# A change to a kernel

A Trainium2 kernel in raw Bass. Each change is traced through the code before it is run; then its result is given, and at the end why.

## The kernel

This version passes the check below. Parts that the changes do not touch are left out, as marked.

~~~python
import math
from contextlib import ExitStack
import numpy as np
import concourse.bass as bass
import concourse.mybir as mybir
F32 = mybir.dt.float32
BF16 = mybir.dt.bfloat16
F16 = mybir.dt.float16
I32 = mybir.dt.int32
ALU = mybir.AluOpType
ACT = mybir.ActivationFunctionType
X = mybir.AxisListType.X
P = 128
# ... lines 14 to 22 left out
EP = 125
ET = E // EP
PAIRS = NB * NB
G = 4
T = -(-(E // P + PAIRS + (G - 1) * NB) // (4 * G)) * (4 * G)
NG = T // G
# ... lines 29 to 38 left out
SW = H + 1
SPB = 10
HOT = 3
CAP = 60.0
class Chain:
    def __init__(self, engine, sem, base=0):
        self.engine, self.sem, self.base, self.n = engine, sem, base, 0
# ... lines 46 to 51 left out
def sort_edges(nc, mem, io):
# ... lines 53 to 59 left out
    with ExitStack() as ctx:
        def sb(name, shape, dt):
            return ctx.enter_context(nc.sbuf_tensor(name, shape, dt))
        def ps(name, shape, dt=F32):
            return ctx.enter_context(nc.psum_tensor(name, shape, dt))
# ... lines 65 to 68 left out
        key = sb("key", [EP, ET], F16)
# ... lines 70 to 94 left out
        before = sb("before", [NB, 1], F32)
        base = sb("base", [NB, NB], F32)
        earlier = sb("earlier", [NB, NB], F32)
# ... lines 98 to 120 left out
        with nc.Block() as block:
# ... lines 122 to 181 left out
            def _(dve):
# ... lines 183 to 197 left out
                ch.step(v.tensor_copy(key[:], keyf[:]))
# ... lines 199 to 201 left out
                ch.step(v.tensor_tensor(turn[:], turn[:], sine, ALU.subtract))
# ... lines 203 to 227 left out
                ch.step(v.tensor_tensor(earlier[:], run[:, :, 0], cnt[:, :, 0], ALU.subtract))
                ch.step(v.tensor_tensor(tot[:], run[:, :, ET - 1], earlier[:], ALU.subtract))
# ... lines 230 to 240 left out
                ch.step(v.tensor_tensor(before[:], before[:], rows[:], ALU.subtract))
# ... lines 242 to 248 left out
                ch.step(v.tensor_tensor(base[:], ends[:], tiles[:], ALU.subtract))
                ch.step(v.scalar_tensor_tensor(base[:], base[:], float(P), earlier[:], ALU.mult, ALU.subtract))
                ch.step(v.tensor_tensor(flat_r, flat_r, flat_c, ALU.subtract))
# ... lines 252 to 288 left out
        turned = [ps(f"turned{b}", [NB, RT, P], BF16) for b in range(2)]
        keys = [ps(f"keys{b}", [EP, 2, 512]) for b in range(2)]
        start = [ps(f"start{b}", [EP, RT, NB]) for b in range(2)]
        ea = io["edge_attr_40"].rearrange("(p t) f -> p t f", p=EP)
        with nc.Block() as block:
# ... lines 294 to 327 left out
            def _(pe):
                with pe.Fori(0, RSTEPS // 2) as i:
                    for b in range(2):
# ... lines 331 to 334 left out
                        for j in range(RT):
                            last = nc.tensor.matmul(keys[b][:, j // 4, (j % 4) * EP:(j % 4 + 1) * EP],
# ... lines 337 to 346 left out
            def _(dve):
                v = nc.vector
                dve.wait_ge(s_zero, 1)
                def hots(n, slot, first):
# ... lines 351 to 355 left out
                    v.tensor_copy(keyp[:, b], key[:, cols]).then_inc(s_hot, 1)
                    v.tensor_tensor(ohb[:, b], sblk[:, cols].unsqueeze(2).to_broadcast([EP, RT, NB]), iota,
                                    ALU.is_equal).then_inc(s_hot, 1)
                def ranks(n, slot, first):
# ... lines 360 to 367 left out
                    for j in range(RT):
                        ch.note(v.scalar_tensor_tensor(
                            same[:, j], keys[b][:, j // 4, (j % 4) * EP:(j % 4 + 1) * EP],
# ... lines 371 to 385 left out
def constants(nc, mem):
    with nc.sbuf_tensor("diff", [P, P], F32) as diff, nc.semaphore("s_diff") as s_diff, \
            nc.semaphore("s_made") as s_made, nc.Block() as block:
        @block.gpsimd
        def _(pool):
            nc.gpsimd.iota(diff[:], [[1, P]], base=0, channel_multiplier=-1,
# ... lines 392 to 396 left out
        def _(dve):
            dve.wait_ge(s_diff, 2)
            for name in ("ident_bf", "ident_hf", "ident"):
                nc.vector.tensor_scalar(mem[name][:], diff[:], 0.0, None, ALU.is_equal).then_inc(s_made, 1)
            nc.vector.tensor_scalar(mem["upper"][:], diff[:], 0.0, None, ALU.is_gt).then_inc(s_made, 1)
            nc.vector.tensor_scalar(mem["lower"][:], diff[:], 0.0, None, ALU.is_lt).then_inc(s_made, 1)
            nc.vector.tensor_scalar(mem["apart"][:], diff[:], 0.0, -BIG, ALU.not_equal, ALU.mult).then_inc(s_made, 1)
            dve.wait_ge(s_made, 6)
def tile_tables(nc, mem):
# ... lines 406 to 408 left out
    with ExitStack() as ctx:
# ... lines 410 to 418 left out
        bank = sb("bank", [1, T])
# ... lines 420 to 427 left out
        with nc.Block() as block:
# ... lines 429 to 433 left out
            def _(dve):
# ... lines 435 to 447 left out
                ch.step(v.tensor_scalar(mem["last"][:], groups[:], 1.0, None, ALU.subtract))
# ... lines 449 to 452 left out
                ch.step(v.tensor_tensor(entry[:], pair, spare[:], ALU.subtract))
# ... lines 454 to 461 left out
                ch.note(v.tensor_scalar(sums_at[:], dblk[:], float(SPB), float(512 - SPB * SW), ALU.is_ge, ALU.mult))
                ch.step(v.tensor_scalar(bank[:], dblk[:], float(2 * SPB), float(512 - SPB * SW),
                                        ALU.is_ge, ALU.mult))
                ch.step(v.tensor_tensor(sums_at[:], sums_at[:], bank[:], ALU.add))
                ch.step(v.scalar_tensor_tensor(sums_at[:], dblk[:], float(SW), sums_at[:], ALU.mult, ALU.add))
                ch.step(v.tensor_copy(mem["spot"][:], sums_at[:]))
def adjacency(nc, mem):
    SLOTS = 4
    with ExitStack() as ctx:
        room = Room(nc, ctx, "a_")
# ... lines 472 to 477 left out
        ptr = [room.ps(f"ptr{b}", [P, G, 2, P], BF16) for b in range(2)]
        sums = [room.ps(f"sums{b}", [P, G, 2 * P]) for b in range(2)]
# ... lines 480 to 491 left out
        with nc.Block() as block:
# ... lines 493 to 506 left out
            def _(act):
                def widen(n, b, first):
                    act.wait_ge(s_hs, n + 1)
                    if past(n, 2):
# ... lines 511 to 524 left out
            def _(pe):
                def turn(n, b, first):
                    pe.wait_ge(s_hot, n + 1)
                    if past(n, 2):
# ... lines 529 to 533 left out
                def products(n, b, first):
                    pe.wait_ge(s_wide, n + 1)
                    if past(n, 2):
                        pe.wait_ge(s_acc, G * (n - 1))
                    for j in range(G):
                        nc.tensor.matmul(sums[b % 2][:, j, 0:P], turned[:, b, j, 2], hd[:, b, j], start=True, stop=True)
                        last = nc.tensor.matmul(sums[b % 2][:, j, P:2 * P], hs_wide[:, b % 2, j],
                                                hd_weighted[:, b % 2, j], start=True, stop=True)
                    last.then_inc(s_sums, 1)
                in_turns(pe, [(turn, 0), (products, 0)], SLOTS)
            @block.vector
            def _(dve):
# ... lines 546 to 557 left out
                def weighted(n, b, first):
                    dve.wait_ge(s_hd, n + 1)
                    if past(n, 2):
                        dve.wait_ge(s_sums, n - 1)
                    v.tensor_tensor(hd_weighted[:, b % 2], hd[:, b], column(b, W), ALU.mult).then_inc(s_hot, 1)
                def add_up(j):
                    def stage(n, b, first):
# ... lines 565 to 568 left out
                        if j > 0 or past(n, 1):
                            dve.wait_ge(s_acc, n * G + j)
                        slot = b * G + j
                        v.scalar_tensor_tensor(acc[:, slot], acc[:, (slot - 1) % (SLOTS * G)],
                                               mem["keep"][:, bass.ds(n * G + j, 1)], sums[b % 2][:, j],
# ... lines 574 to 596 left out
class Room:
# ... lines 598 to 602 left out
    def ps(self, name, shape, dt=F32):
        return self.ctx.enter_context(self.nc.psum_tensor(self.prefix + name, shape, dt))
# ... lines 605 to 610 left out
def in_turns(engine, stages, slots=2, count=NG):
# ... lines 612 to 627 left out
def laps(engine, stages, slots=12, count=NG):
    most = max(lag for _, lag in stages)
    assert most < slots and count % slots == 0
    def turn(n, slot, lap):
        for stage, lag in stages:
            if isinstance(n, int):
                if 0 <= n - lag < count:
                    stage(n - lag, (n - lag) % slots, (n - lag) // slots)
            else:
                stage(n - lag, (slot - lag) % slots, lap if slot >= lag else lap - 1)
    start = -(-(most + slots) // slots)
    for n in range(slots * start):
        turn(n, n % slots, None)
    with engine.Fori(start, count // slots) as i:
        for b in range(slots):
            turn(slots * i + b, b, i)
    for n in range(count, count + most):
        turn(n, n % slots, None)
def loaded(n, slot, each, slots):
    return each * (n // slots) + each if isinstance(n, int) else (each // slots) * (n - slot) + each
def past(n, count):
    return not isinstance(n, int) or n >= count
# ... lines 650 to 665 left out
def norm(nc, dve, ch, sc, out, x, g=None, b=None):
# ... lines 667 to 672 left out
    ch.step(v.tensor_tensor(out, x, per_node(sc.mean[:], H), ALU.subtract))
# ... lines 674 to 692 left out
def in_thirds(v, ch, table, row, at, x, rest):
# ... lines 694 to 696 left out
    ch.step(v.tensor_tensor(rest, x, parts[0], ALU.subtract))
    ch.step(v.tensor_copy(parts[1], rest))
    ch.step(v.tensor_tensor(parts[2], rest, parts[1], ALU.subtract))
# ... lines 700 to 712 left out
def start_nodes(nc, mem, io):
    for name, shape, dt in (("h", [P, NB, H], F32), ("x", [P, NB, H], F32), ("mult", [P, NB], F32),
                            ("logm", [P, NB], F32), ("sums", [P, NB, SW], F32),
                            ("rows", [P, 2 + 2 * LAYERS, H], F32),
                            ("nothing", [1, P], F32), ("zeros", [1, SPB * SW], F32)):
# ... lines 718 to 723 left out
    with ExitStack() as ctx:
        room = Room(nc, ctx, "i_")
# ... lines 726 to 735 left out
        banks = [room.ps(f"bank{b}", [P, 512]) for b in range(2)]
        ej = room.ps("ej", [P, 2, 512])
# ... lines 738 to 795 left out
                v.tensor_scalar(clipped[:], mem["mult"][:], 1.0, None, ALU.max).then_inc(s_clip, 1)
                dve.wait_ge(s_x, 32)
                ch.note(v.tensor_tensor(gd[:, :, 0:H], mem["x"][:], per_node(mem["mult"][:], H), ALU.mult))
                ch.note(v.tensor_copy(gd[:, :, 80], mem["mult"][:]))
# ... lines 800 to 807 left out
def places(nc, pe, mem, n):
# ... lines 809 to 812 left out
    both = values[0]
# ... lines 814 to 816 left out
    if not isinstance(n, int):
        for j in range(G):
            for base in mem["table_d_at"]:
                pe.to_reg(at[j] * 2 + base)
        for base in mem["table_s_at"]:
            pe.to_reg(s * 2 + base)
    return at
def spots(nc, mem, n):
    _, values = nc.values_load_multi_w_load_instructions(
        mem["spot"][0:1, bass.ds(n * G, G)], engines=[nc.tensor.engine], min_val=0, max_val=3 * 512 - SW,
        skip_runtime_bounds_check_because="tile_tables works them out from blocks below NB")
    return values
def gather(nc, out, hot, table, at, w):
    for k in range(3):
        last = nc.tensor.matmul(out, hot, table[k][:, bass.ds(at, w)], start=(k == 0), stop=(k == 2))
    return last
def zero_sums(nc, mem, sums):
    for c in range(3):
        last = nc.tensor.matmul(sums[:, c, 0:SPB * SW], mem["nothing"][:], mem["zeros"][:], start=True, stop=False,
                                skip_group_check=True)
    return last
def add_sums(nc, sums, at, hot, msg):
    flat = sums[:].rearrange("p c w -> p (c w)")
    return nc.tensor.matmul(flat[:, bass.ds(at, SW)], hot, msg, start=False, stop=False, skip_group_check=True)
def read_sums(nc, v, ch, mem, sums):
    for c in range(3):
        n = min(SPB, NB - c * SPB)
        ch.step(v.tensor_copy(mem["sums"][:, c * SPB:c * SPB + n], sums[:, c, 0:n * SW].rearrange(
            "p (c w) -> p c w", w=SW)))
def gate_pass(nc, mem, io):
    SLOTS = 4
    with ExitStack() as ctx:
        room = Room(nc, ctx, "g_")
        rec = room.sb("rec", [P, SLOTS, G * RW])
        hot = room.sb("hot", [P, SLOTS, G, HOT, P], BF16)
        eaT = room.sb("eaT", [RBF, 2, G * P])
        act_t = room.sb("act_t", [H + 1, 2, G * P])
        msg3 = room.sb("msg3", [P, 2, 3, G, SW], BF16)
        rest = room.sb("rest", [P, G, SW])
        msg = room.sb("msg", [P, 2, G, SW])
# ... lines 857 to 863 left out
        parts = room.sb("parts", [P, SW, NG])
# ... lines 865 to 870 left out
        eat = room.ps("eat", [RBF, G * P])
        zp = room.ps("zp", [H, G * P])
        got = [room.ps(f"got{b}", [P, G, 113]) for b in range(2)]
        gate = [room.ps(f"gate{b}", [P, 512]) for b in range(2)]
        sums = [room.ps(f"sums{b}", [P, 512]) for b in range(2)]
# ... lines 876 to 879 left out
        with nc.Block() as block:
            @block.sync
            def _(sp):
                def load(n, b, first):
# ... lines 884 to 889 left out
                    sp.dma_start(hot[:, b].rearrange("p g k c -> p (g k c)"),
# ... lines 891 to 897 left out
            def _(act):
                def copy_attributes(n, b, first):
                    act.wait_ge(s_eat, n + 1)
                    if past(n, 2):
                        act.wait_ge(s_z, n - 1)
                    nc.scalar.copy(eaT[:, b % 2], eat[:]).then_inc(s_eac, 1)
                def silu(n, b, first):
                    act.wait_ge(s_z, n + 1)
                    if past(n, 2):
                        act.wait_ge(s_gate, n - 1)
                    nc.scalar.activation(act_t[0:H, b % 2], zp[:], ACT.Silu, bias=f1b[:, 0:1]).then_inc(s_silu, 1)
                def keep_sums(n, b, first):
                    act.wait_ge(s_agg, n + 1)
                    nc.scalar.copy(parts[:, :, bass.ds(n, 1)].rearrange("p w o -> p (w o)"),
                                   sums[b % 2][:, 0:SW]).then_inc(s_part, 1)
                act.wait_ge(s_w, 64)
                act.wait_ge(s_one, 1)
                in_turns(act, [(copy_attributes, 0), (keep_sums, 4), (silu, 0)], SLOTS)
            @block.tensor
            def _(pe):
# ... lines 918 to 920 left out
                def turn_attributes(n, b, first):
                    pe.wait_ge(s_in[b], loaded(n, b, 32, SLOTS))
                    if past(n, 1):
# ... lines 924 to 929 left out
                def gathers(n, b, first):
                    if past(n, 2):
                        pe.wait_ge(s_msg, n - 1)
                    for j in range(G):
                        gather(nc, got[b % 2][:, j, 0:81], hot[:, b, j, 0], mem["table_d"], at[j], 81)
                        last = gather(nc, got[b % 2][:, j, 81:113], hot[:, b, j, 1], mem["table_s"], at[G], GD)
                    last.then_inc(s_got, 1)
                def filters(n, b, first):
                    pe.wait_ge(s_eac, n + 1)
                    if past(n, 1):
# ... lines 940 to 942 left out
                def make_gates(n, b, first):
                    pe.wait_ge(s_silu, n + 1)
                    if past(n, 2):
# ... lines 946 to 951 left out
                def add(n, b, first):
                    pe.wait_ge(s_split, n + 1)
                    if past(n, 2):
                        pe.wait_ge(s_part, n - 1)
                    for j in range(G):
                        for k in range(3):
                            last = nc.tensor.matmul(sums[b % 2][:, 0:SW], hot[:, b, j, 2], msg3[:, b % 2, k, j],
# ... lines 959 to 961 left out
                in_turns(pe, [(read_places, 0), (turn_attributes, 0), (make_gates, 1), (gathers, 0), (filters, 0),
                              (add, 3)], SLOTS)
            @block.vector
            def _(dve):
# ... lines 966 to 990 left out
                def high(n, b, first):
                    dve.wait_ge(s_msg, n + 1)
                    if past(n, 2):
                        dve.wait_ge(s_agg, n - 1)
                    v.tensor_copy(msg3[:, b % 2, 0], msg[:, b % 2]).then_inc(s_third, 1)
                def less_high(n, b, first):
                    dve.wait_ge(s_third, 3 * n + 1)
                    v.tensor_tensor(rest[:], msg[:, b % 2], msg3[:, b % 2, 0], ALU.subtract).then_inc(s_third, 1)
# ... lines 999 to 1001 left out
                def least(n, b, first):
                    dve.wait_ge(s_third, 3 * n + 3)
                    v.tensor_tensor(msg3[:, b % 2, 2], rest[:], msg3[:, b % 2, 1], ALU.subtract
                                    ).then_inc(s_split, 1)
                in_turns(dve, [(shifted, 1), (high, 2), (times_h, 1), (less_high, 2), (mults, 1), (middle, 2),
# ... lines 1007 to 1011 left out
def after_gate(nc, mem):
    with ExitStack() as ctx:
        room = Room(nc, ctx, "ag_")
# ... lines 1015 to 1017 left out
        with nc.Block() as block:
# ... lines 1019 to 1022 left out
            def _(dve):
                v = nc.vector
                ch = Chain(dve, s_dve)
                ch.step(v.tensor_scalar(total[:], mem["sums"][:, :, H], 1e-8, None, ALU.max))
                ch.step(v.reciprocal(total[:], total[:]))
                ch.step(v.tensor_tensor(mem["h"][:], mem["sums"][:, :, 0:H], per_node(total[:], H), ALU.mult))
                ch.step(v.tensor_tensor(mem["h"][:], mem["h"][:], mem["x"][:], ALU.add))
                norm(nc, dve, ch, sc, mem["h"][:], mem["h"][:], mem["rows"][:, 0], mem["rows"][:, 1])
def attention_tables(nc, mem, io, layer):
    with ExitStack() as ctx:
        room = Room(nc, ctx, f"t{layer}_")
        hT = room.sb("hT", [H, NB * P])
        w = room.sb("w", [H, 2 * H])
        rows = room.sb("rows", [P, 4, H])
        q = room.sb("q", [P, NB, SW])
        kk = room.sb("kk", [P, NB, SW])
        rest = room.sb("rest", [P, NB, SW])
        ones = room.sb("ones", [P, NB])
        s_w, s_dve, s_turned, s_copied, s_qk = (room.sem(n) for n in ("s_w", "s_dve", "s_turned", "s_copied", "s_qk"))
        sc = NormScratch(room)
        banks = [room.ps(f"bank{b}", [P, 512]) for b in range(2)]
        qk = room.ps("qk", [P, 5, 512])
        with nc.Block() as block:
            @block.sync
            def _(sp):
                sp.dma_start(w[:, 0:H], io["L0_gnn_Wq"][layer]).then_inc(s_w, 16)
                sp.dma_start(w[:, H:2 * H], io["L0_gnn_Wk"][layer]).then_inc(s_w, 16)
                for k, name in enumerate(("gq", "bq", "gk", "bk")):
                    sp.dma_start(rows[:, k], io["L0_gnn_" + name][layer].partition_broadcast(P)).then_inc(s_w, 16)
            @block.scalar
            def _(act):
                copy_turned(nc, act, hT, H, banks, s_turned, s_copied)
                norm_root(nc, act, sc, 1)
                norm_root(nc, act, sc, 2)
            @block.tensor
            def _(pe):
                turn_nodes(nc, pe, mem["h"], H, banks, s_turned, s_copied, mem["ident"][:])
                pe.wait_ge(s_copied, QUADS)
                pe.wait_ge(s_w, 96)
                for c in range(NB):
                    last = nc.tensor.matmul(qk[:, c // 5, (c % 5) * 2 * H:(c % 5 + 1) * 2 * H],
                                            hT[:, c * P:(c + 1) * P], w[:], start=True, stop=True)
                last.then_inc(s_qk, 1)
            @block.vector
            def _(dve):
                v = nc.vector
                ch = Chain(dve, s_dve)
                ch.note(v.memset(q[:, :, H], 1.0))
                ch.step(v.tensor_copy(kk[:, :, H], mem["logm"][:]))
                dve.wait_ge(s_qk, 1)
                dve.wait_ge(s_w, 96)
                for c in range(5):
                    block_qk = qk[:, c, 0:10 * H].rearrange("p (c w) -> p c w", w=2 * H)
                    ch.note(v.tensor_copy(q[:, 5 * c:5 * c + 5, 0:H], block_qk[:, :, 0:H]))
                    ch.step(v.tensor_copy(kk[:, 5 * c:5 * c + 5, 0:H], block_qk[:, :, H:2 * H]))
                in_thirds(v, ch, mem["table_d"], DW, SW, mem["h"][:], rest[:, :, 0:H])
                ch.step(v.memset(ones[:], 1.0))
                in_thirds(v, ch, mem["table_d"], DW, SW + H, ones[:].unsqueeze(2), rest[:, :, 0:1])
                norm(nc, dve, ch, sc, q[:, :, 0:H], q[:, :, 0:H], rows[:, 0], rows[:, 1])
                norm(nc, dve, ch, sc, kk[:, :, 0:H], kk[:, :, 0:H], rows[:, 2], rows[:, 3])
                in_thirds(v, ch, mem["table_d"], DW, 0, kk[:], rest[:])
                in_thirds(v, ch, mem["table_s"], SW3, 0, q[:], rest[:])
def attention_pass(nc, mem, layer):
    SLOTS = 12
    KEPT = 4
    with ExitStack() as ctx:
        room = Room(nc, ctx, f"s{layer}_")
        rec = room.sb("rec", [P, SLOTS, G * RW])
        hot = room.sb("hot", [P, SLOTS, G, HOT, P], BF16)
        key = room.sb("key", [P, G, SW])
        prod = room.sb("prod", [P, G, SW])
        raw = room.sb("raw", [P, KEPT, G])
        diff = room.sb("diff", [P, 2, G])
        es = room.sb("es", [P, 2, G])
        msg = room.sb("msg", [P, KEPT, G, SW])
        rest = room.sb("rest", [P, KEPT, G, SW])
        least = room.sb("least", [P, KEPT, G, SW], BF16)
        tops_at = -(-nc.sbuf_base // 32) * 32
        tops = room.sb("tops", [P, NG], BF16)
        parts = room.sb("parts", [P, SW, NG])
        s_in = [room.sem(f"s_in{b}") for b in range(SLOTS)]
        s_got, s_key, s_prod, s_raw, s_mt, s_top, s_ref, s_less, s_diff, s_es, s_msg = (
            room.sem(n) for n in ("s_got", "s_key", "s_prod", "s_raw", "s_mt", "s_top", "s_ref", "s_less",
                                  "s_diff", "s_es", "s_msg"))
# ... lines 1107 to 1117 stand in the diff
            return ap.bitcast(BF16).rearrange("p (w h) -> p w h", h=2)[:, :, 1]
        with nc.Block() as block:
            @block.sync
            def _(sp):
                def load(n, b, lap):
                    if past(n, SLOTS):
                        sp.wait_ge(s_raw, n - (SLOTS - 1))
                    sp.dma_start(rec[:, b], mem["REC_G"][bass.ds(n, 1)].rearrange("g p w -> p (g w)")
                                 ).then_inc(s_in[b], 16)
                    if past(n, SLOTS):
                        sp.wait_ge(s_agg, n - (SLOTS - 1))
                    sp.dma_start(hot[:, b].rearrange("p g k c -> p (g k c)"),
                                 mem["OHT"][bass.ds(n, 1)].rearrange("g p w -> p (g w)")).then_inc(s_in[b], 16)
                laps(sp, [(load, 0)], SLOTS)
            @block.tensor
            def _(pe):
                at = {}
# ... lines 1135 to 1147 stand in the diff
                    last.then_inc(s_got, 1)
                def turn_scores(n, b, lap):
                    pe.wait_ge(s_raw, n + 1)
                    if past(n, 1):
                        pe.wait_ge(s_top, n)
                    for j in range(G):
                        nc.tensor.matmul(mt[:, j], mem["apart"][:], hot[:, b, j, 1], start=True, stop=False)
                        last = nc.tensor.matmul(mt[:, j], upper(raw[:, b % KEPT, j:j + 1]).to_broadcast([P, P]),
                                                mem["ident_bf"][:], start=False, stop=True)
                    last.then_inc(s_mt, 1)
# ... lines 1158 to 1164 stand in the diff
                    pe.wait_ge(s_split, n + 1)
                    if past(n, 1):
                        pe.wait_ge(s_part, n)
                    for j in range(G):
                        thirds = (upper(msg[:, b % KEPT, j]), upper(rest[:, b % KEPT, j]), least[:, b % KEPT, j])
                        for k in range(3):
# ... lines 1171 to 1177 stand in the diff
                    act.wait_ge(s_diff, n + 1)
                    nc.scalar.activation(es[:, b % 2], diff[:, b % 2], ACT.Exp).then_inc(s_es, 1)
                def messages(n, b, lap):
                    act.wait_ge(s_es, n + 1)
                    if past(n, KEPT):
                        act.wait_ge(s_agg, n - (KEPT - 1))
                    for j in range(G):
                        last = nc.scalar.activation(msg[:, b % KEPT, j], gotd[b % KEPT][:, j, SW:2 * SW], ACT.Copy,
                                                    scale=es[:, b % 2, j:j + 1])
                    last.then_inc(s_msg, 1)
                def keep_sums(n, b, lap):
# ... lines 1189 to 1195 stand in the diff
                    pool.wait_ge(s_msg, n + 1)
                    if past(n, KEPT):
                        pool.wait_ge(s_agg, n - (KEPT - 1))
                    nc.gpsimd.tensor_tensor(rest[:, b % KEPT].rearrange("p g w -> p (g w)"),
                                            msg[:, b % KEPT].rearrange("p g w -> p (g w)"),
                                            upper(msg[:, b % KEPT].rearrange("p g w -> p (g w)")), ALU.subtract
                                            ).then_inc(s_rest, 1)
                def less_middle(n, b, lap):
                    pool.wait_ge(s_rest, n + 1)
                    nc.gpsimd.tensor_tensor(least[:, b % KEPT].rearrange("p g w -> p (g w)"),
# ... lines 1206 to 1212 stand in the diff
                def keys(n, b, lap):
                    dve.wait_ge(s_got, n + 1)
                    v.scalar_tensor_tensor(key[:], r3(b)[:, :, 0:SW], 0.1, gotd[b % KEPT][:, :, 0:SW],
# ... lines 1216 to 1222 stand in the diff
                def top(n, b, lap):
                    dve.wait_ge(s_mt, n + 1)
                    v.tensor_reduce(tops[:, bass.ds(n, 1)], mt[:].rearrange("p j e -> p (j e)"), X, ALU.max
                                    ).then_inc(s_top, 1)
                def differences(n, b, lap):
# ... lines 1228 to 1239 stand in the diff
        with nc.Block() as block:
            @block.scalar
            def _(act):
                act.wait_ge(s_scale, 1)
                nc.scalar.activation(scale, scale, ACT.Exp).then_inc(s_exp, 1)
            @block.vector
            def _(dve):
                v = nc.vector
                ch = Chain(dve, s_dve)
                ch.step(v.tensor_copy(most, tops[:]))
                ch.step(v.tensor_tensor_scan(best, mem["fresh"][:], most, 0.0, ALU.add, ALU.max))
                ch.note(v.memset(scale[:, 0, 0:1], 0.0))
                ch.note(v.tensor_tensor(scale[:, 0, 1:NG], best[:, 0:NG - 1], best[:, 1:NG], ALU.subtract))
                ch.step(v.tensor_tensor(scale[:, 1], most, best, ALU.subtract))
                v.tensor_scalar(scale, scale, 20.0, None, ALU.min).then_inc(s_scale, 1)
                dve.wait_ge(s_exp, 1)
                ch.step(v.tensor_tensor(scale[:, 0], scale[:, 0], mem["goes_on"][:], ALU.mult))
                ch.step(v.tensor_tensor(parts[:], parts[:], scale[:, 1].unsqueeze(1).to_broadcast([P, SW, NG]),
                                        ALU.mult))
                add_groups(nc, dve, ch, mem, parts, scale[:, 0])
def add_groups(nc, dve, ch, mem, parts, carry):
    v = nc.vector
    for w in range(SW):
        ch.note(v.tensor_tensor_scan(parts[:, w], carry, parts[:, w], 0.0, ALU.mult, ALU.add))
    dve.wait_ge(ch.sem, ch.base + ch.n)
    for c in range(NB):
        at = nc.vector.value_load(mem["last"][0:1, c:c + 1], min_val=0, max_val=NG - 1)
        ch.note(v.tensor_copy(mem["sums"][:, c], parts[:, :, bass.ds(at, 1)].rearrange("p w o -> p (w o)")))
    dve.wait_ge(ch.sem, ch.base + ch.n)
def update(nc, mem, io, layer):
    with ExitStack() as ctx:
        room = Room(nc, ctx, f"u{layer}_")
        hT = room.sb("hT", [H, NB * P])
        mT = room.sb("mT", [H, NB * P])
        aT = room.sb("aT", [H, NB * P])
        mean = room.sb("mean", [P, NB, H])
        z = room.sb("z", [P, NB, H])
        den = room.sb("den", [P, NB])
        wm = room.sb("wm", [H, H])
        wu = room.sb("wu", [H, 2, H])
        s_w, s_dve, s_turned, s_copied, s_turned2, s_copied2, s_mean, s_m, s_mc, s_z = (
            room.sem(n) for n in ("s_w", "s_dve", "s_turned", "s_copied", "s_turned2", "s_copied2", "s_mean", "s_m",
                                  "s_mc", "s_z"))
        sc = NormScratch(room)
        banks = [room.ps(f"bank{b}", [P, 512]) for b in range(2)]
        mbank = [room.ps(f"mbank{b}", [H, 512]) for b in range(2)]
        zp = room.ps("zp", [P, 3, 512])
        with nc.Block() as block:
            @block.sync
            def _(sp):
                sp.dma_start(wm[:], io["L0_gnn_Wm"][layer]).then_inc(s_w, 16)
                sp.dma_start(wu[:], io["L0_gnn_Wu"][layer].rearrange("(k p) n -> p k n", p=H)).then_inc(s_w, 16)
            @block.scalar
            def _(act):
                copy_turned(nc, act, hT, H, banks, s_turned, s_copied)
                copy_turned(nc, act, mT, H, banks, s_turned2, s_copied2)
                for q in range(QUADS):
                    n = min(4, NB - 4 * q) * P
                    act.wait_ge(s_m, q + 1)
                    nc.scalar.copy(aT[:, 4 * q * P:4 * q * P + n], mbank[q % 2][:, 0:n]).then_inc(s_mc, 1)
                norm_root(nc, act, sc, 1)
            @block.tensor
            def _(pe):
                turn_nodes(nc, pe, mem["h"], H, banks, s_turned, s_copied, mem["ident"][:])
                pe.wait_ge(s_copied, QUADS)
                pe.wait_ge(s_mean, 1)
                turn_nodes(nc, pe, mean, H, banks, s_turned2, s_copied2, mem["ident"][:])
                pe.wait_ge(s_w, 32)
                for q in range(QUADS):
                    n = min(4, NB - 4 * q) * P
                    pe.wait_ge(s_copied2, q + 1)
                    if q >= 2:
                        pe.wait_ge(s_mc, q - 1)
                    nc.tensor.matmul(mbank[q % 2][:, 0:n], wm[:], mT[:, 4 * q * P:4 * q * P + n],
                                     start=True, stop=True).then_inc(s_m, 1)
                for c in range(NB):
                    pe.wait_ge(s_mc, c // 4 + 1)
                    out = zp[:, c // SPB, (c % SPB) * H:(c % SPB + 1) * H]
                    nc.tensor.matmul(out, hT[:, c * P:(c + 1) * P], wu[:, 0], start=True, stop=False)
                    last = nc.tensor.matmul(out, aT[:, c * P:(c + 1) * P], wu[:, 1], start=False, stop=True)
                last.then_inc(s_z, 1)
            @block.vector
            def _(dve):
                v = nc.vector
                ch = Chain(dve, s_dve)
                ch.step(v.tensor_scalar(den[:], mem["sums"][:, :, H], 1e-10, None, ALU.add))
                ch.step(v.reciprocal(den[:], den[:]))
                v.tensor_tensor(mean[:], mem["sums"][:, :, 0:H], per_node(den[:], H), ALU.mult).then_inc(s_mean, 1)
# ... lines 1328 to 1338 left out
        room = Room(nc, ctx, f"r{k}_")
# ... lines 1340 to 1350 left out
def propagate(nc, mem, half, steps, degrees):
    SLOTS = 5
    TURNS = NB // SLOTS
    rounds = steps + degrees
    with ExitStack() as ctx:
        room = Room(nc, ctx, f"p{half}_")
# ... lines 1357 to 1360 left out
        add = room.sb("add", [H, NB * P])
# ... lines 1362 to 1368 left out
        acc = room.ps("acc", [P, QUADS, 512])
# ... lines 1370 to 1373 left out
        with nc.Block() as block:
# ... lines 1375 to 1384 left out
            def _(pe):
# ... lines 1386 to 1392 left out
                def products(k, i, first):
# ... lines 1394 to 1401 left out
                with pe.Fori(0, rounds) as k:
                    pe.wait_ge(s_f, k * QUADS + QUADS)
                    products(k, 0, True)
                    with pe.Fori(1, TURNS) as i:
                        products(k, i, False)
# ... lines 1407 to 1487 left out
def relation_nodes(nc, mem, io):
    with ExitStack() as ctx:
        room = Room(nc, ctx, "q_")
# ... lines 1491 to 1498 left out
        banks = [room.ps(f"bank{b}", [P, 512]) for b in range(2)]
        h2p = [room.ps(f"h2p{b}", [P, 3, 512]) for b in range(2)]
# ... lines 1501 to 1555 left out
def relation_pass(nc, mem):
    SLOTS = 6
    with ExitStack() as ctx:
        room = Room(nc, ctx, "l_")
# ... lines 1560 to 1562 left out
        msg = room.sb("msg", [P, SLOTS, G, SW])
# ... lines 1564 to 1566 left out
        sums = room.ps("sums", [P, 3, 512])
# ... lines 1568 to 1570 left out
        with nc.Block() as block:
            @block.sync
            def _(sp):
                def load(n, b, lap):
                    if past(n, SLOTS):
# ... lines 1576 to 1578 left out
                laps(sp, [(load, 0)], SLOTS)
            @block.gpsimd
            def _(pool):
                def rows(n, b, lap):
                    if past(n, SLOTS):
# ... lines 1584 to 1592 left out
                laps(pool, [(rows, 0)], SLOTS)
            @block.tensor
            def _(pe):
                def add(n, b, lap):
                    pe.wait_ge(s_msg, n + 1)
                    at = spots(nc, mem, n)
                    for j in range(G):
                        last = add_sums(nc, sums, at[j], oh[:, b, j], msg[:, b, j])
                    last.then_inc(s_agg, 1)
                zero_sums(nc, mem, sums)
                laps(pe, [(add, 0)], SLOTS)
            @block.vector
            def _(dve):
# ... lines 1606 to 1608 left out
                def messages(n, b, lap):
                    ch = Chain(dve, s_dve, n * 2)
                    dve.wait_ge(s_in[b], 16 * lap + 16)
                    if past(n, SLOTS):
# ... lines 1613 to 1619 left out
                laps(dve, [(messages, 0)], SLOTS)
                dve.wait_ge(s_agg, NG)
                ch = Chain(dve, s_dve, NG * 2)
                read_sums(nc, v, ch, mem, sums)
def finish(nc, mem, io, out):
    with ExitStack() as ctx:
        room = Room(nc, ctx, "f_")
# ... lines 1627 to 1631 left out
        with nc.Block() as block:
# ... lines 1633 to 1643 left out
            def _(dve):
# ... lines 1645 to 1647 left out
                ch.step(v.tensor_tensor(mem["h"][:], mem["sums"][:, :, 0:H], per_feature(b2[:]), ALU.add))
# ... lines 1649 to 1692 left out
~~~

## The check

Each version is built for the chip and then run in the instruction-level simulator with its race detector on. The run must end, and the outputs must be finite and agree with the reference within bounds. A version can fail by a data race, a semaphore race, a deadlock, NaN or inf, wrong values, a read of memory that it has not written, or a refusal by the build. The simulator fills memory that was never written with NaN and refuses most reads of bytes that still belong to an earlier tile. The race detector takes semaphore waits and drains, with what follows from them, as order. Queue order serves between TensorE's matmuls and transposes, except in the row-tile case below; on another engine it does not order a compute instruction's write after an earlier compute instruction's read, whatever the distance. It also counts as data races, when nothing orders them, two engines on one PSUM bank and 32-partition quadrant, reads included; two matmuls from different row tiles of one tiling mode into one bank and quadrant; and two Pool instructions in which different Q7 cores both read or both write the same 16 partitions, the cores being counted from each operand's start partition. A wait on an engine's compute instruction covers its earlier compute instructions. Most reads of SBUF or PSUM bytes last written under another tensor's name are refused, padding included.

## Change 1, to the kernel above

~~~diff
--- before.py
+++ after.py
@@ -1107,11 +1107,10 @@
         s_rest, s_split, s_agg, s_part, s_dve, s_scale, s_exp = (
             room.sem(n) for n in ("s_rest", "s_split", "s_agg", "s_part", "s_dve", "s_scale", "s_exp"))
         gotd = [room.ps(f"gotd{b}", [P, G, 2 * SW]) for b in range(KEPT)]
-        small = [room.ps(f"small{b}", [P, 512]) for b in range(2)]
-        gotq = [small[b][:, 0:G * SW].rearrange("p (g w) -> p g w", w=SW) for b in range(2)]
-        refs = [small[b][:, G * SW:G * SW + G] for b in range(2)]
+        gotq = [room.ps(f"gotq{b}", [P, G, SW]) for b in range(2)]
         mt = room.ps("mt", [P, G, P])
         sums = room.ps("sums", [P, 512])
+        refs = [sums[:, 64 + b * G:64 + (b + 1) * G] for b in range(KEPT)]
         def r3(b):
             return rec[:, b].rearrange("p (j w) -> p j w", w=RW)
         def upper(ap):
@@ -1135,13 +1134,13 @@
                 def addresses(n, b, lap):
                     at[b] = places(nc, pe, mem, n)
                     if not isinstance(n, int):
-                        pe.to_reg((n - 2) * 2 + tops_at)
+                        pe.to_reg((n - 3) * 2 + tops_at)
                 def gathers(n, b, lap):
                     pe.wait_ge(s_in[b], 32 * lap + 32)
                     if past(n, KEPT):
                         pe.wait_ge(s_msg, n - (KEPT - 1))
-                    if past(n, 3):
-                        pe.wait_ge(s_less, n - 2)
+                    if past(n, 2):
+                        pe.wait_ge(s_prod, n - 1)
                     for j in range(G):
                         gather(nc, gotd[b % KEPT][:, j], hot[:, b, j, 0], mem["table_d"], at[b][j], 2 * SW)
                         last = gather(nc, gotq[b % 2][:, j], hot[:, b, j, 1], mem["table_s"], at[b][G], SW)
@@ -1158,7 +1157,7 @@
                 def gather_tops(n, b, lap):
                     pe.wait_ge(s_top, n + 1)
                     for j in range(G):
-                        last = nc.tensor.matmul(refs[(b + 1) % 2][:, j:j + 1], hot[:, b, j, 1],
+                        last = nc.tensor.matmul(refs[b % KEPT][:, j:j + 1], hot[:, b, j, 1],
                                                 tops[:, bass.ds(n, 1)], start=True, stop=True)
                     last.then_inc(s_ref, 1)
                 def add(n, b, lap):
@@ -1171,7 +1170,7 @@
                             last = nc.tensor.matmul(sums[:, 0:SW], hot[:, b, j, 2], thirds[k],
                                                     start=(j == 0 and k == 0), stop=(j == G - 1 and k == 2))
                     last.then_inc(s_agg, 1)
-                laps(pe, [(addresses, 0), (add, 5), (gathers, 0), (turn_scores, 1), (gather_tops, 2)], SLOTS)
+                laps(pe, [(addresses, 0), (turn_scores, 2), (gather_tops, 3), (add, 5), (gathers, 0)], SLOTS)
             @block.scalar
             def _(act):
                 def exponent(n, b, lap):
@@ -1189,7 +1188,7 @@
                     act.wait_ge(s_agg, n + 1)
                     nc.scalar.copy(parts[:, :, bass.ds(n, 1)].rearrange("p w o -> p (w o)"),
                                    sums[:, 0:SW]).then_inc(s_part, 1)
-                laps(act, [(keep_sums, 5), (exponent, 2), (messages, 2)], SLOTS)
+                laps(act, [(exponent, 3), (messages, 3), (keep_sums, 5)], SLOTS)
             @block.gpsimd
             def _(pool):
                 def less_high(n, b, lap):
@@ -1206,7 +1205,7 @@
                                             rest[:, b % KEPT].rearrange("p g w -> p (g w)"),
                                             upper(rest[:, b % KEPT].rearrange("p g w -> p (g w)")), ALU.subtract
                                             ).then_inc(s_split, 1)
-                laps(pool, [(less_high, 2), (less_middle, 2)], SLOTS)
+                laps(pool, [(less_high, 3), (less_middle, 3)], SLOTS)
             @block.vector
             def _(dve):
                 v = nc.vector
@@ -1216,7 +1215,7 @@
                                            ALU.mult, ALU.add).then_inc(s_key, 1)
                 def products(n, b, lap):
                     dve.wait_ge(s_key, n + 1)
-                    v.tensor_tensor(prod[:], key[:], gotq[b % 2], ALU.mult).then_inc(s_prod, 1)
+                    v.tensor_tensor(prod[:], key[:], gotq[b % 2][:], ALU.mult).then_inc(s_prod, 1)
                 def totals(n, b, lap):
                     dve.wait_ge(s_prod, n + 1)
                     v.tensor_reduce(raw[:, b % KEPT], prod[:], X, ALU.add).then_inc(s_raw, 1)
@@ -1228,12 +1227,12 @@
                     dve.wait_ge(s_ref, n + 1)
                     if past(n, 2):
                         dve.wait_ge(s_es, n - 1)
-                    v.tensor_tensor(diff[:, b % 2], raw[:, b % KEPT], refs[(b + 1) % 2], ALU.subtract
+                    v.tensor_tensor(diff[:, b % 2], raw[:, b % KEPT], refs[b % KEPT], ALU.subtract
                                     ).then_inc(s_less, 1)
                 def capped(n, b, lap):
                     dve.wait_ge(s_less, n + 1)
                     v.tensor_scalar(diff[:, b % 2], diff[:, b % 2], CAP, None, ALU.min).then_inc(s_diff, 1)
-                laps(dve, [(keys, 0), (products, 0), (differences, 2), (totals, 0), (capped, 2), (top, 1)], SLOTS)
+                laps(dve, [(top, 2), (differences, 3), (keys, 0), (capped, 3), (products, 0), (totals, 0)], SLOTS)
         late = rec[:].rearrange("p s w -> p (s w)")
         most, best = late[:, 0:NG], late[:, NG:2 * NG]
         scale = late[:, 2 * NG:4 * NG].rearrange("p (k g) -> p k g", g=NG)
~~~

### Trace

1. Hunks in order.
- Hunk 1: `small0/1`, which held `gotq` and `refs` together, go. `gotq0/1` become tensors `[P, G, SW]`, and `refs` becomes four 4-column slices of `sums`, columns 64 to 79.
- Hunk 2: the `to_reg` expression goes from `n - 2` to `n - 3`. The wait of `gathers` changes from `s_less >= n - 2` to `s_prod >= n - 1`.
- Hunk 3: `gather_tops` writes `refs[b % KEPT]`.
- Hunk 4: PE order becomes addresses 0, turn_scores 2, gather_tops 3, add 5, gathers 0.
- Hunk 5: ACT order becomes exponent 3, messages 3, keep_sums 5.
- Hunk 6: Pool lags go from 2 to 3.
- Hunk 7: `products` reads `gotq[b % 2][:]`.
- Hunk 8: `differences` reads `refs[b % KEPT]`. DVE order becomes top 2, differences 3, keys 0, capped 3, products 0, totals 0.

2. Space and shapes. The PSUM tensor count is unchanged: four `gotd`, two `gotq` in place of two `small`, `mt` and `sums`. `refs[3]` ends at column 80 of 512, and `sums[:, 0:SW]` ends at SW = 33 (`got` is 113 wide, 81 + 32, with H = 32), so the columns are disjoint. VectorE may read one PSUM tensor, and `differences` has one (`raw` is in SBUF). Legal.

3. Do the new lags deadlock? PE turn n:
- turn_scores(n-2) needs totals(n-2) from DVE turn n-2 and top(n-3) from DVE turn n-1.
- gather_tops(n-3) needs the same top.
- add(n-5) needs less_middle(n-5) from Pool turn n-2 and keep_sums(n-6) from ACT turn n-1.
- gathers(n) needs messages(n-4) from ACT turn n-1 and products(n-2).

DVE turn n needs PE turn n, in PE's own order: `s_mt`, then `s_ref`, then `s_got`. ACT turn n needs capped(n-3) from DVE turn n, then add(n-5). Every wait points to an earlier turn or to an earlier stage of the same turn. No cycle.

4. Is `gotq` safe with the new wait? gathers(n) overwrites slot n % 2, last read by products(n-2). `s_prod >= n - 1` is that instruction's increment, so this closes. `gotd` slot n % 4 was read by keys(n-4) and messages(n-4). `s_msg >= n - 3` covers the second, and `s_prod` covers the first as an earlier DVE instruction.

5. `raw` slot n % 4: totals(n) overwrites what differences(n-4) and turn_scores(n-4) read. capped(n-4) in DVE turn n-1 waited `s_less >= n - 3`, and top(n-4) waited `s_mt`. Closed. For `es` slot n % 2: exponent(n) writes after messages(n-2) read. Its `s_diff` wait leads back through `s_ref` to gather_tops(n) in PE turn n+3. Before that, gathers(n+2) waited `s_msg >= n - 1`, which is messages(n-2). Closed.

6. Accumulation bits. `gather_tops` uses `start=True` in the bank where `add` accumulates. The Trainium skill's PSUM page says such a matmul clears the written bits of the whole bank over the written quadrants. Could that break the sum? The twelve matmuls of `add` are contiguous on PE, with gather_tops before them, and the next `add` starts afresh. Data is kept, so keep_sums still reads right values. No wrong sum from this.

7. Who touches the `sums` bank now? PE writes it in `gather_tops` and `add`, DVE reads it in `differences`, and ACT reads it in `keep_sums`. The PSUM page says any two of these engines on one bank and quadrant at once collide, disjoint columns and reads included. So every cross-engine pair needs a semaphore order, though the column sets are separate.

8. gather_tops(m+1) against differences(m). Take m = 0.
- PE turn 3: turn_scores(1), gather_tops(0) giving `s_ref` = 1, then gathers(3), which waits `s_prod >= 2` (products(1), DVE turn 1).
- PE turn 4: turn_scores(2) waits `s_raw >= 3` (totals(2), DVE turn 2) and `s_top >= 2` (top(1)); gather_tops(1) waits `s_top >= 2` again.
- DVE turn 3: top(1), then differences(0), then keys(3).

Is differences(0) implied by any of those waits? The latest DVE event PE needs is top(1), which stands just before differences(0). The `s_msg` wait of gathers applies only from n = 4, later in that turn. So gather_tops(1) may write the bank while differences(0) reads it. Nothing orders the pair.

9. `add` against `differences`, PE turn 5. gather_tops(2) releases differences(2) through `s_ref` = 3, and PE goes straight to add(0). That waits `s_split >= 1` only, since `past(0, 1)` is false. less_middle(0) follows differences(0), not differences(2). So add(0) writes the bank PE has just told DVE to read. A middle turn, n = 20: add(15) waits `s_split >= 16` and `s_part >= 15`, neither reaching differences(17). The removed `s_less` wait was the only PE wait on that counter in the printed pass.

10. `gather_tops` against `keep_sums`. add(0) in PE turn 5 releases keep_sums(0). In turn 6, PE runs turn_scores(4) and then gather_tops(3), waiting on `s_raw` and `s_top` only; gathers(5) before it waits `s_msg >= 2`, which is messages(1) in ACT turn 4. keep_sums(0) is in ACT turn 5. The first `s_part` wait comes only in add(1), after gather_tops(3). Again unordered. ACT keep_sums and DVE differences are also two readers of one bank, with no wait joining neighbouring turns.

11. The remaining index changes agree. `(n - 3) * 2 + tops_at` matches the lag of gather_tops; `refs[b % KEPT]` is written and read with the same b; Pool at lag 3 follows messages at lag 3.

12. Weighing: slot reuse, lags and values hold. Putting `refs` in the `sums` bank without a PE wait on `s_less` leaves PE writes unordered with DVE reads from gather_tops(1) on, and with ACT reads from gather_tops(3) on. The earliest pair is differences(0) with gather_tops(1); the pair of step 9 recurs each turn. The forecast is a PSUM bank conflict reported as a data race.

Verdict before the run: it fails with a data race (chance of passing: 3 in 100).

### Result

The version failed with a data race.

~~~text
PsumBankConflict: PSUM bank conflict (core 0): PE WRITE(s0_sums) and the earlier DVE READ(s0_sums) both use PSUM bank 7, partitions 0-31, and nothing orders them: the earlier instruction is DVE instruction #9149 and engine PE is only synchronized with DVE instructions through #9148.
Prior Instruction I-11262 : DVE TensorTensor wait:S[s0_s_ref]>=1 out=[dt.float32@s0_diff_set:[[8, 128], [1, 4]]] in=[dt.float32@s0_raw_set:[[16, 128], [1, 4]], dt.float32@s0_sums_set+64:[[512, 128], [1, 4]]] op=AluOpType.subtract  update:S[s0_s_less]++1
Current Instruction I-6788 :  PE Matmult wait:S[s0_s_top]>=2 out=[dt.float32@s0_sums_set+68:[[512, 128], [1, 1]]] in=[dt.bfloat16@s0_tops_set+1:[[372, 128], [1, 1]], dt.bfloat16@s0_hot_set+1664:[[18432, 128], [1, 128]]] start_tensor_calc=True stop_tensor_calc=True tile_size=(128, 128) tile_position=(0, 0) 
~~~

## Trying a fix

Step 8 found this: `s0_sums_set+64` is `refs[0]`, read by differences(0), DVE #9149; `+68` is `refs[1]`, written by gather_tops(1) after `s_top` 2, reaching #9148. Placing each ref in its own `gotd` bank also removes the pairs of steps 9 and 10.

~~~diff
--- before.py
+++ after.py
@@ -1107,9 +1107,10 @@
         s_rest, s_split, s_agg, s_part, s_dve, s_scale, s_exp = (
             room.sem(n) for n in ("s_rest", "s_split", "s_agg", "s_part", "s_dve", "s_scale", "s_exp"))
-        gotd = [room.ps(f"gotd{b}", [P, G, 2 * SW]) for b in range(KEPT)]
+        wide = [room.ps(f"gotd{b}", [P, 512]) for b in range(KEPT)]
+        gotd = [wide[b][:, 0:2 * G * SW].rearrange("p (g w) -> p g w", w=2 * SW) for b in range(KEPT)]
         gotq = [room.ps(f"gotq{b}", [P, G, SW]) for b in range(2)]
         mt = room.ps("mt", [P, G, P])
         sums = room.ps("sums", [P, 512])
-        refs = [sums[:, 64 + b * G:64 + (b + 1) * G] for b in range(KEPT)]
+        refs = [wide[b][:, 2 * G * SW:2 * G * SW + G] for b in range(KEPT)]
         def r3(b):
             return rec[:, b].rearrange("p (j w) -> p j w", w=RW)
~~~

In each `gotd` bank, gathers(n), keys(n), gather_tops(n), differences(n), messages(n) and gathers(n+4) now follow one another through `s_got`, `s_top`, `s_ref`, the `s_less`, `s_diff`, `s_es` chain and `s_msg`. `sums` keeps only `add` and `keep_sums`, joined by `s_agg` and `s_part`. Columns 264 to 267 fit in 512, and eight banks remain. The new lags are the remaining risk, with a semaphore race the likeliest hidden fault; their slots and waits recount cleanly. Chance of passing: 90 in 100.

The patched version passed the check.

The run confirms that the patch cures the fault: each ref now shares a bank ordered by waits already present, and none is added. The failing version's stage order and `s_prod` wait passed with it. The placement in `sums` is given up; four slots stay. "Columns 264 to 267" rests on H = 32, which no printed line gives. SW is at most 51, since `0:SPB * SW` must lie within 512 columns, so a ref ends by column 412 and fits its bank in any case. The patched version was not run on a chip. No other printed place needs mending.

## Why change 1 failed

The deciding rule is that of the Trainium skill's PSUM page: two engines on one bank and quadrant at once collide even on disjoint columns, with wrong read data and status 1004. A chip whose accesses overlap would be harmed.

Before the change, `refs` lay in the two `small` banks, and `gathers(n)` waited `s_less >= n - 2` before the later `gather_tops` of its turn, so PE passed each `differences` read first. `sums` was used by PE and ACT alone, ordered by `s_agg` and `s_part`.

The trace in hindsight. The forecast was right, and step 8 decided it.

Step 2 guessed "SW = 33": H is not printed, and 32 is the width of the `table_s` gather. `0:SPB * SW` within a 512-column bank bounds SW at 51, so the columns are still disjoint.

Step 10's "no wait joining neighbouring turns" is too wide. `exponent` waits `s_diff` before the `keep_sums` of its turn, so the read by `differences` is ordered before it; only the reverse direction is open.

The pairs of steps 9 and 10 were not reported by a run of their own. The patched version has neither, since its `sums` holds no `refs`. It keeps the lags and the order of the stages of the failing version, so its pass bears out the deadlock check of step 3 and the slot checks of steps 4 and 5.

To carry over. When a small PSUM buffer moves into a bank that other engines use, check each cross-engine pair on the whole bank, in every 32-partition quadrant that both touch, and follow each remaining wait to the exact instruction it covers; separate columns and extra slots give no order.
